# A change to a kernel

A Trainium2 kernel in Tile. Each change is traced through the code before it is run; then its result is given, and at the end why.

## The inputs

From the reference program:

~~~python
kernel_name = 'mk_gnn_resnorm_d1_gnn_r8_608c05'
~~~

The reference program's inputs, by name, type and shape:

~~~text
x: float32 [6250, 256]
src: int32 [200000]
dst: int32 [200000]
L0_gnn_W_gc: float32 [256, 256]
L0_gnn_b_gc: float32 [256]
L0_gnn_W_res: float32 [256, 256]
L0_gnn_b_res: float32 [256]
L0_gnn_Wg: float32 [256, 64]
L0_gnn_bg: float32 [64]
L0_gnn_w1: float32 [64, 256, 512]
L0_gnn_b1: float32 [64, 512]
L0_gnn_w2: float32 [64, 512, 256]
L0_gnn_b2: float32 [64, 256]
L0_gnn_gamma: float32 [256]
L0_gnn_beta: float32 [256]
~~~

## The kernel

This version passes the check below. Parts that the changes do not touch are left out, as marked.

~~~python
from contextlib import ExitStack
import concourse.bass as bass
import concourse.tile as tile
from concourse import mybir
from concourse.bass import ds
from concourse.masks import make_identity
from concourse._compat import with_exitstack
F32 = mybir.dt.float32
F32R = mybir.dt.float32r
BF16 = mybir.dt.bfloat16
FP16 = mybir.dt.float16
I32 = mybir.dt.int32
# ... lines 13 to 16 left out
PSUM = bass.MemoryType.PSUM
DRAM = bass.MemoryType.DRAM
# ... lines 19 to 22 left out
N = 6250
TP = 125
NT = N // TP
D = 256
H = 512
E = 64
# ... lines 29 to 34 left out
WIN = 128
ACW = N + WIN
PAD = 16384
FAR = float(1 << 20)
# ... lines 39 to 44 left out
SIZES = ((2, 416), (5, 384), (7, 320), (12, 288), (22, 256), (31, 224), (40, 192), (46, 160), (64, 128))
FIRST = max(s for r, s in SIZES)
MOST = -(-FIRST // 128)
HAVE = [max(r for r, s in SIZES if s > 128 * k) for k in range(1, MOST)]
ENDS = [r + sum(min(r, h) for h in HAVE) for r in HAVE]
# ... lines 50 to 56 stand in the diff
    return r + sum(min(r, h) for h in HAVE), 1 + sum(r < h for h in HAVE), next(s for a, s in SIZES if r < a)
SYNCED = mybir.DependencyInfo(mybir.DependencyClass.Sync, mybir.DependencyReason.DATA)
def _node(g):
    return N * min(1.0, g * 128 / NE) ** 2
def _plan():
    def density(g):
        return NE / (2.0 * (N * max(_node(g), 0.5)) ** 0.5)
# ... lines 64 to 98 left out
DENSE, GATHER, DENSE_PE = _plan()
GD = GATHER[0][0]
ND = len(DENSE)
# ... lines 102 to 110 left out
def gnn_moe_kernel(ctx, tc, x_in, src, dst, bases, nexts, firsts, parts, lasts, W_gc, b_gc, W_res, b_res, Wg, bg, w1, b1, w2, b2,
                   gamma, beta, out):
    nc = tc.nc
    V, S, G, T = nc.vector, nc.scalar, nc.gpsimd, nc.tensor
    def floor_div(o, v, by):
        V.tensor_scalar(o, v, 1.0 / by, 0.5 / by - 0.5, op0=ALU.mult, op1=ALU.add)
        V.tensor_scalar(o, o, MAGIC, MAGIC, op0=ALU.add, op1=ALU.subtract)
    def node_rows(ap, t0, n):
        return ap[t0 * TP:(t0 + n) * TP, :].rearrange("(t p) d -> p t d", p=TP)
    def node_dma(eng, to_sbuf, tile_ap, rows):
        for a, b in ((0, 112), (112, TP)):
            if to_sbuf:
                eng.dma_start(out=tile_ap[a:b], in_=rows[a:b])
            else:
                eng.dma_start(out=rows[a:b], in_=tile_ap[a:b])
    def bcast_rows(ap, n):
        return ap.rearrange("(o d) -> o d", o=1).to_broadcast([n, ap.shape[0]])
    def f32(ap):
        return ap.bitcast(F32)
    dram = ctx.enter_context(tc.tile_pool(name="dram", bufs=1, space=DRAM))
# ... lines 131 to 139 stand in the diff
    iota_f = const.tile([128, 128], F32, name="iota_f")
    G.iota(iota_f, pattern=[[1, 128]], base=0, channel_multiplier=0,
           allow_small_or_imprecise_dtypes=True)
    iota_h = const.tile([128, 512], FP16, name="iota_h")
    for k in range(4):
        V.tensor_scalar(iota_h[:, k * 128:(k + 1) * 128], iota_f, float(k * 128), None, op0=ALU.add)
    iota_2 = const.tile([128, 128, 2], BF16, name="iota_2")
    V.tensor_copy(iota_2, iota_f[:, :, None].to_broadcast([128, 128, 2]))
    pidx = const.tile([128, 1], F32, name="pidx")
    G.iota(pidx, pattern=[[0, 1]], base=0, channel_multiplier=1,
# ... lines 150 to 152 left out
    ones = const.tile([128, 128], F32, name="ones")
    V.memset(ones, 1.0)
# ... lines 155 to 158 left out
    bsum = const.tile([TP, D], F32, name="bsum")
    wgate = const.tile([128, 2, E], F32, name="wgate")
    bgate = const.tile([TP, E], F32, name="bgate")
    with tc.tile_pool(name="edges", bufs=1) as ep, ExitStack() as later:
# ... lines 163 to 174 left out
        some = ep.tile([1, 1], I32, name="some")
# ... lines 176 to 185 left out
        with tc.tile_pool(name="deg", bufs=1) as dp, tc.tile_pool(name="hot", bufs=2) as hp, \
                tc.tile_pool(name="ld", bufs=2) as ld, \
                tc.tile_pool(name="ps_deg", bufs=1, space=PSUM) as ps_deg, \
                tc.tile_pool(name="ps_a", bufs=2, space=PSUM) as ps_a:
# ... lines 190 to 197 left out
            part = dp.tile([128, 2, ND], F32, name="part")
# ... lines 199 to 227 left out
            away = dp.tile([128, 2, ND], F32, name="away")
# ... lines 229 to 231 left out
            zeros = dp.tile([128, D + 2], F32, name="zeros")
# ... lines 233 to 297 left out
            held = ps_deg.tile([128, ND], F32, name="held")
            def turned(t):
                pt = ps_a.tile([128, 2, TP], F32, name="pt")
                for k in range(2):
                    T.transpose(pt[:, k, :], state[t - t % 2][:, t % 2, k * 128:(k + 1) * 128], ident[:TP, :TP])
                load(t + 4)
                state["fT", t] = ld.tile([128, 2, TP], F32, name="fT")
                S.copy(state["fT", t], pt)
            def project(t):
                pr = ps_a.tile([TP, 2 * D], F32, name="pr")
                for k in range(2):
                    T.matmul(pr, state["fT", t][:, k, :], wcat[:, k, :], start=(k == 0), stop=(k == 1))
# ... lines 310 to 312 left out
                S.copy(hx[:, t % 2, :], pr)
                if t % 2:
                    node_dma(nc.sync, False, hx[:, :, D:], node_rows(r_dram, t - 1, 2))
                    node_dma(nc.sync, True, f32(hrow[:, t - 1:t + 1, D:2 * D]), hx[:, :, :D])
            dstf = dp.tile([128, NGR], F32, name="dstf", tag="dst")
# ... lines 318 to 327 stand in the diff
                hot_hi = hp.tile([128, CG // 2, NT, 2], BF16, name="hot_hi")
                hot_pairs(hot_hi, hi_b, c0, CG, NT)
                hot_lo = hp.tile([128, CG // 2, 128, 2], BF16, name="hot_lo")
                hot_pairs(hot_lo, *((lo_b, c0) if c0 < LG else (lo_t, c0 - LG)), CG, 128)
                if i == 2:
                    split(HEAD, NGR)
                    G.tensor_tensor(following[:, :GD], following[:, :GD], key[:, :GD], ALU.subtract)
# ... lines 335 to 337 left out
                if i >= 8:
# ... lines 339 to 342 left out
                    if 1 <= c <= ND:
                        T.matmul(held[:, c - 1:c], at_or_past[c - 1], ones_b[:, :1], start=True, stop=True)
                    if c == ND:
                        placed()
                turned(i + 1)
                for c in range(CG):
                    r = c % 2
# ... lines 350 to 360 stand in the diff
                    nc.scalar.dma_start(out=z_dram[6272:ACW, :], in_=zeros[:ACW - 6272, :])
                if i % 6 == 0 and 6 <= i <= 42:
                    r = i // 6 * 7
                    nc.scalar.dma_start(out=z_dram[0:6272, :].rearrange("(p r) d -> p r d", p=128)[:, r - 7:r, :],
                                        in_=zeros[:, None, :].to_broadcast([128, 7, D + 2]))
# ... lines 366 to 368 left out
            S.activation(mis[:, NGU:], dstf[:, NGU:], AF.Copy)
# ... lines 370 to 373 left out
            pd = ps_a.tile([TP, 128], F32, name="pd", tag="pt")
            T.transpose(pd, dsb[:, :TP], ident)
# ... lines 376 to 379 left out
            V.tensor_tensor(kd, dstf[:, :GD], key[:, :GD], ALU.subtract)
# ... lines 381 to 451 left out
        with tc.tile_pool(name="cnt", bufs=1) as cp, tc.tile_pool(name="rows", bufs=1) as rp, \
                tc.tile_pool(name="res", bufs=1) as rsp, \
                tc.tile_pool(name="hotg", bufs=2) as hg, \
                tc.tile_pool(name="hotc", bufs=2) as hc, tc.tile_pool(name="xs", bufs=1) as xs, \
                tc.tile_pool(name="ps_c", bufs=4, space=PSUM) as ps_c, \
                tc.tile_pool(name="ps_s", bufs=1, space=PSUM) as ps_s, \
                tc.tile_pool(name="ps_g", bufs=2, space=PSUM) as ps_g:
# ... lines 459 to 465 left out
            def fetch(r, idx):
                G.indirect_dma_start(out=f32(r[:, :2 * D]), out_offset=None, in_=h_dram[:, :],
                                     in_offset=bass.IndirectOffsetOnAxis(ap=idx, axis=0))
# ... lines 469 to 471 left out
            def rows_of(col, name):
                to = rsp.tile([WIN, WIN], F32, name=name)
# ... lines 474 to 502 left out
            def count(g):
                c, j, i = groups[g]
                g0, k, w, n = DENSE[c]
                if i == 0:
                    live["pc"] = ps_c.tile([128, 512], F32, name="pc")
                r = g % PAIRS
                pc = live["pc"][:, :NT * w]
# ... lines 510 to 520 left out
            def multiply(c, t):
# ... lines 522 to 524 left out
                if t == 25:
                    to = rsp.tile([128, WIN], F32, name="to")
                    V.tensor_scalar(to, iota_f, spos[:, c:c + 1], okc[:, c:c + 1], op0=ALU.is_equal,
                                    op1=ALU.mult)
                    live["to"] = to
                    if c:
                        live["over"] = rows_of(c, "overd")
                if t == NT - 1:
                    sums = rsp.tile([128, D + 2], F32, name="sums")
                    S.copy(sums, sm)
                    live["sums"] = sums
            def spread(c):
                pw = banks[c % 2][:, :D + 2]
                T.matmul(pw, live["to"], live["sums"], start=True, stop=(c == 0))
                if c:
                    T.matmul(pw, live["over"], ends_met["dense"], start=False, stop=(c < ND - 1))
                if c == ND - 1:
                    T.matmul(pw, rows_of(ND, "overd"), ends_met["gather"], start=False, stop=True)
                ends_met["dense"] = sums_done(pw, c)
            made = {"below": 0, "above": NT, "gathered": len(GATHER)}
            def x_load(rows_z, rows_r, n):
                z = xs.tile([TP, 2, D + 2], F32, name="z")
                xr = xs.tile([TP, 2, D], F32, name="xr2")
# ... lines 548 to 554 stand in the diff
                S.activation(s_in[:, :n], s_in[:, :n], AF.Sqrt)
                V.reciprocal(s_in[:, :n], s_in[:, :n])
                for u in range(n):
# ... lines 558 to 563 stand in the diff
                        T.transpose(bank[:, (2 * u + k) * TP:(2 * u + k + 1) * TP], xr[:, u, k * 128:(k + 1) * 128],
                                    ident[:TP, :TP])
                xT = xs.tile([128, 4 * TP], F32, name="xT", bufs=1)
                S.copy(xT[:, :2 * n * TP], bank[:, :2 * n * TP])
                return xT
            def x_logits(bank, xT, n):
                for u in range(n):
                    for k in range(2):
                        T.matmul(bank[:TP, u * E:(u + 1) * E], xT[:, (2 * u + k) * TP:(2 * u + k + 1) * TP],
                                 wgate[:, k, :], start=(k == 0), stop=(k == 1))
            def x_top(bank, n, to, toi):
                logit = xs.tile([TP, 2, E], F32, name="logit", bufs=1)
                V.tensor_tensor(logit[:, :n, :], bank[:TP, :n * E].rearrange("p (t e) -> p t e", t=n),
                                bgate[:, None, :].to_broadcast([TP, n, E]), ALU.add)
                best = xs.tile([TP, 2, 8], F32, name="best")
                besti = xs.tile([TP, 2, 8], U32, name="besti")
# ... lines 580 to 582 left out
                V.tensor_copy(to, best[:, :n, :2])
                V.tensor_copy(toi, besti[:, :n, :2])
            def x_next(c):
# ... lines 586 to 589 left out
                elif made["above"] - above >= 2:
# ... lines 591 to 594 left out
                live["x"] = (t0, *x_load(node_rows(z_dram, t0, 2), node_rows(r_dram, t0, 2), 2))
            def x_step(c, t):
                bank = banks[(c + 1) % 2]
                twice = c >= ND - 2
# ... lines 599 to 605 stand in the diff
                        live["xT"] = (now[0], x_turn(bank, now[2], 2))
                    if c and (c, t) != (ND - 1, 38):
                        x_next(c)
                if u == (14 if twice else 22) and "xT" in live:
# ... lines 610 to 639 left out
            rows = [(i, g) for i, (g0, k) in reversed(list(enumerate(GATHER))) for g in range(g0, g0 + k)]
# ... lines 641 to 688 left out
            ge = later.enter_context(tc.tile_pool(name="gen", bufs=1))
# ... lines 690 to 692 left out
            with tc.For_i(0, n_groups, 1) as gi:
# ... lines 694 to 720 left out
                n_win = nc.values_load(numi, min_val=0, max_val=N // WIN + 1,
                                       skip_runtime_bounds_check_because="counted from the node numbers")
                with tc.For_i(0, n_win, 1):
                    at = ge.tile([128, 1], F32, name="at")
                    V.tensor_sub(at, ends[:, 0:1], start)
# ... lines 726 to 730 left out
                    V.tensor_scalar(hot, iota_f, at, None, op0=ALU.is_equal)
                    add_rows(pg, ring[0], hot, True, True)
                    res = rsp.tile([WIN, D + 2], F32, name="res_e", tag="sums")
                    S.copy(res, pg)
                    add_to_nodes(res, zi)
                    V.tensor_scalar(start, start, float(WIN), None, op0=ALU.add)
            with tc.For_i(0, NT, 1) as ti:
# ... lines 738 to 744 stand in the diff
                x_top(banks[1], 1, most, mosti)
                V.tensor_copy(top[:, ds(ti, 1), :], most)
                V.tensor_copy(topi[:, ds(ti, 1), :], mosti)
# ... lines 748 to 759 stand in the diff
    tile_b = rpool.tile([TP, NT], BF16, name="tile_b")
    digit = rpool.tile([TP, 2], F32, name="digit")
    past = rpool.tile([TP, 2, NT], F32, name="past")
    blk = rpool.tile([TP, 2, NT], F32, name="blk")
    inb = rpool.tile([TP, 2, NT], BF16, name="inb")
    valid = rpool.tile([TP, 2, NT], F32, name="valid")
    first_of = rpool.tile([TP, E], F32, name="first_of")
    dump8 = rpool.tile([128, FULL], F32, name="dump8")
    rtp = tc.tile_pool(name="rt", bufs=1)
    rt = rtp.__enter__()
    iota_e = rt.tile([TP, E, NT], BF16, name="iota_e")
    G.tensor_copy(iota_e, iota_f[:TP, :E, None].to_broadcast([TP, E, NT]))
    going = rt.tile([TP, E, NT], BF16, name="going")
    G.memset(going, 1.0)
    G.memset(going[:, :, 0:1], 0.0)
# ... lines 775 to 785 stand in the diff
        G.tensor_scalar(first_of[:, h:], first_of[:, h:], float(h), None, op0=ALU.add)
    lower = rt.tile([E, E], F32, name="lower")
    G.tensor_scalar(lower, iota_f[:E, :E], pidx[:E], None, op0=ALU.is_lt)
    number = rt.tile([E, 128], F32, name="number")
    G.tensor_copy(number, pidx[:E].to_broadcast([E, 128]))
    falls = rt.tile([E, 2, len(SIZES)], F32, name="falls")
    for k, (r, s) in enumerate(SIZES):
        G.memset(falls[:, 0, k:k + 1], float(r))
        G.memset(falls[:, 1, k:k + 1], float(s - SIZES[k + 1][1] if k + 1 < len(SIZES) else s))
    step_b = rt.tile([1, TP], BF16, name="step_b")
    G.memset(step_b, STEP)
    with tc.tile_pool(name="xw", bufs=1) as xw, tc.tile_pool(name="xl", bufs=3) as xl, \
            tc.tile_pool(name="xt", bufs=4) as xt, \
            tc.tile_pool(name="ps_x", bufs=3, space=PSUM) as ps_x:
        b1row = xw.tile([E, H], F32, name="b1row")
        turned = {}
# ... lines 802 to 808 stand in the diff
            pl = turned["pl"]
            for k in range(2):
                T.matmul(pl[:, t - ta, :], turned[t][:, k, :], wgate[:, k, :], start=(k == 0), stop=(k == 1))
        ta, tb = left_over
# ... lines 813 to 838 stand in the diff
            for t in range(max(ta, tb - 2), tb):
                route(t)
            logit = xt.tile([TP, tb - ta, E], F32, name="logit")
            V.tensor_tensor(logit, turned["pl"], bgate[:, None, :].to_broadcast([TP, tb - ta, E]), ALU.add)
            best = xt.tile([TP, tb - ta, 8], F32, name="best")
            besti = xt.tile([TP, tb - ta, 8], U32, name="besti")
            for t in range(ta, tb):
                V.max(out=best[:, t - ta, :], in_=logit[:, t - ta, :])
                V.max_index(out=besti[:, t - ta, :], in_max=best[:, t - ta, :], in_values=logit[:, t - ta, :])
# ... lines 848 to 860 stand in the diff
            S.copy(b1T[:, k, :], pb)
    with tc.using_default_side("right"):
        wp = ctx.enter_context(tc.tile_pool(name="wt", bufs=3))
        gx = ctx.enter_context(tc.tile_pool(name="gx", bufs=8))
# ... lines 865 to 867 left out
    def in_order(ins):
        if not as_written:
            tc.keep_in_program_order(ins)
    def first_weights(at):
        er = nc.values_load(at, engines=(SP_E, DVE_E), min_val=0, max_val=E - 1,
                            skip_runtime_bounds_check_because="an expert")
        w1s = wp.tile([128, 2, H], F32, name="w1s")
        in_order(nc.sync.dma_start(out=w1s, in_=w1v[ds(er, 1)].rearrange("o p k h -> (o p) k h")))
        b1c = gx.tile([128, 4], F32, name="b1c", bufs=4)
        V.tensor_copy(b1c, b1T[:, :, ds(er, 1)].rearrange("p c o -> p (c o)"))
        return w1s, b1c
    def second_weights(at):
        er = nc.values_load(at, engines=(SP_E,), min_val=0, max_val=E - 1,
                            skip_runtime_bounds_check_because="an expert")
        w2s = wp.tile([128, 4, D], F32, name="w2s")
        b2s = wp.tile([128, D], F32, name="b2s")
        in_order(nc.sync.dma_start(out=w2s, in_=w2v[ds(er, 1)].rearrange("o p k d -> (o p) k d")))
        in_order(nc.sync.dma_start(out=b2s, in_=b2[ds(er, 1), :].to_broadcast([128, D])))
        return w2s, b2s
    ex = rt.tile([TP, 2, NT], F32, name="ex")
    V.tensor_copy(ex, topi[:, :, 0:2].rearrange("p t j -> p j t"))
    exb = rt.tile([TP, 2, NT], BF16, name="exb")
    V.tensor_copy(exb, ex)
    pick = []
    for j in range(2):
        o = rt.tile([TP, E, NT], BF16, name=f"pick{j}")
        V.tensor_tensor(o, exb[:, j, None, :].to_broadcast([TP, E, NT]), iota_e, ALU.is_equal)
        pick.append(o)
    both = rt.tile([TP, E, NT], BF16, name="both")
    V.tensor_add(both, pick[0], pick[1])
    incl = rt.tile([TP, E, NT], BF16, name="incl")
    V.tensor_tensor_scan(incl.rearrange("p e t -> p (e t)"), going.rearrange("p e t -> p (e t)"),
                         both.rearrange("p e t -> p (e t)"), 0.0, op0=ALU.mult, op1=ALU.add)
    g2 = rt.tile([TP, NT], F32, name="g2")
    V.tensor_sub(g2, top[:, :, 1], top[:, :, 0])
    S.activation(g2, g2, AF.Exp)
# ... lines 904 to 911 stand in the diff
        cps = ps_r.tile([128, 3, E], F32, name="cps")
        T.matmul(cps[:TP, 0, :], ones_b[:TP, :TP], incl[:, :, NT - 1], start=True, stop=True)
        cnt = rt.tile([TP, E], F32, name="cnt")
        V.tensor_copy(cnt, cps[:TP, 0, :])
        scr = rt.tile([TP, E], F32, name="scr")
        own = rt.tile([E, 1], F32, name="own")
        V.scalar_tensor_tensor(scr[:E], cnt[:E], 1.0, ident[:E, :E], op0=ALU.mult, op1=ALU.mult, accum_out=own)
        more_of = rt.tile([E, 1], F32, name="more_of")
        V.scalar_tensor_tensor(scr[:E], cnt[:E], own, ones[:E, :E], op0=ALU.is_gt, op1=ALU.mult, accum_out=more_of)
        place = rt.tile([E, 1], F32, name="place")
        V.scalar_tensor_tensor(scr[:E], cnt[:E], own, lower, op0=ALU.is_equal, op1=ALU.mult, accum_out=place)
        V.tensor_add(place, place, more_of)
        first_b = rt.tile([E, 1], F32, name="first_b")
        for k, h in enumerate(HAVE):
            V.scalar_tensor_tensor(first_b, place, float(h), first_b if k else place, op0=ALU.min, op1=ALU.add)
        T.transpose(cps[:, 1, :], first_b.to_broadcast([E, 128]), ident[:E, :E])
        at_place = rt.tile([E, E], F32, name="at_place")
        V.tensor_scalar(at_place, iota_f[:E, :E], place, None, op0=ALU.is_equal)
        T.matmul(cps[:, 2, :], number, at_place, start=True, stop=True)
# ... lines 931 to 951 left out
    turns = [r for _, r in sorted(((r - a + 0.5) / (b - a), r) for a, b in kinds for r in range(a, b))]
    firsts_of, seconds_of = [], []
    for k, r in enumerate(turns[:3]):
        firsts_of.append(first_weights(order[0:1, r:r + 1]))
        if k < 2:
            seconds_of.append(second_weights(order[0:1, r:r + 1]))
    floor_div(past, both_r, STEP)
    rank = rt.tile([TP, 2, NT], F32, name="rank")
    V.scalar_tensor_tensor(rank, past, -float(STEP), both_r, op0=ALU.mult, op1=ALU.add)
    floor_div(blk, rank, 128)
    V.scalar_tensor_tensor(inb, blk, -128.0, rank, op0=ALU.mult, op1=ALU.add)
    lack = rt.tile([TP, 2, NT], F32, name="lack")
    for k, c in enumerate(ENDS):
        V.scalar_tensor_tensor(lack, past, float(c), lack if k else blk, op0=ALU.is_ge, op1=ALU.add)
    col = rt.tile([TP, 2, NT], F32, name="col")
    V.scalar_tensor_tensor(col, past, 1.0, blk, op0=ALU.add, op1=ALU.add)
    V.scalar_tensor_tensor(col, lack, float(MOST), col, op0=ALU.is_lt, op1=ALU.mult)
# ... lines 969 to 974 stand in the diff
            for j in range(2):
                shape = [TP, TB // 2, 128, 2]
                q = pool.tile(shape, BF16, name="q")
                V.tensor_tensor(q, inb[:, j, t0:t0 + TB].rearrange("p (c r) -> p c r", r=2)[:, :, None, :]
                                .to_broadcast(shape), iota_2[:TP, None, :, :].to_broadcast(shape), ALU.is_equal)
                q_p = pool.tile(shape, BF16, name="q_p")
                S.activation(q_p, q, AF.Copy, scale=digit[:, j:j + 1])
                q_t = pool.tile(shape, BF16, name="q_t")
                V.tensor_tensor(q_t, q, tile_b[:, t0:t0 + TB].rearrange("p (c r) -> p c r", r=2)[:, :, None, :]
                                .to_broadcast(shape), ALU.mult)
                shape = [TP, TB // 2, n, 2]
                cols = pool.tile(shape, BF16, name="cols")
                V.tensor_tensor(cols, blk_b[:, j, t0:t0 + TB].rearrange("p (c r) -> p c r", r=2)[:, :, None, :]
                                .to_broadcast(shape), iota_2[:TP, None, :n, :].to_broadcast(shape), ALU.is_equal)
                for i in range(TB):
                    t = t0 + i
# ... lines 991 to 997 stand in the diff
        V.scalar_tensor_tensor(idf, id_t, float(2 * TP), idp, op0=ALU.mult, op1=ALU.add)
# ... lines 999 to 1014 stand in the diff
    rtp.__exit__(None, None, None)
    fpool = ctx.enter_context(tc.tile_pool(name="fpool", bufs=1))
    fb = fpool.tile([TP, NT, D], F32, name="fb")
    gam = fpool.tile([TP, D], F32, name="gam")
    nc.scalar.dma_start(out=gam, in_=bcast_rows(gamma, TP))
    bet = fpool.tile([TP, D], F32, name="bet")
    nc.scalar.dma_start(out=bet, in_=bcast_rows(beta, TP))
    with tc.tile_pool(name="ex", bufs=2) as xp, \
# ... lines 1023 to 1040 stand in the diff
                return tc.keep_in_program_order(w) if really else w
            return start
        def rows_in(idc, m, static=True):
# ... lines 1044 to 1055 stand in the diff
                for kk in range(2):
# ... lines 1057 to 1064 stand in the diff
                for kk in range(2):
# ... lines 1066 to 1073 stand in the diff
                for c in range(4):
                    T.matmul(py[:n], hT[:, c, k * 128:k * 128 + n], w2s[:, c, :], start=(c == 0),
# ... lines 1076 to 1100 stand in the diff
                    ahead(e)
                if 0 <= e < E - EARLY:
                    rows.append(rows_in(columns(ids, e + EARLY), slots_of_turn[e + EARLY]))
                first, second = [], []
                if e + 1 < E:
# ... lines 1106 to 1119 stand in the diff
                if e % 4 == 1 and e > 4 and e // 4 * 4 - 4 < NT:
                    t0 = e // 4 * 4 - 4
                    n = min(4, NT - t0)
                    G.tensor_tensor(fb[:, t0:t0 + n, :], fb[:, t0:t0 + n, :],
                                    bet[:, None, :].to_broadcast([TP, n, D]), ALU.add)
        def ahead(e):
            if e % 4 == 2:
                t0 = e // 4 * 4
                n = min(4, NT - t0)
                if n > 0:
                    for a, b in ((0, 112), (112, TP)):
                        nc.sync.dma_start(out=fb[a:b, t0:t0 + n, :], in_=node_rows(x_in, t0, n)[a:b])
            if e + 2 < E:
                seconds_of.append(second_weights(order[0:1, turns[e + 2]:turns[e + 2] + 1]))
            if e + 3 < E:
                firsts_of.append(first_weights(order[0:1, turns[e + 3]:turns[e + 3] + 1]))
        with tc.manual_schedule(engines={PE_E, ACT_E, DVE_E, SP_E}):
            as_written.append(True)
            slotted()
            as_written.clear()
        n_left = nc.values_load(nleft, min_val=0, max_val=1,
                                skip_runtime_bounds_check_because="a flag")
        with tc.For_i(0, n_left, 1), tc.tile_pool(name="all", bufs=1) as ap:
# ... lines 1143 to 1149 stand in the diff
                id_t = ps_h.tile([128, FIRST], F32, name="id_h", tag="ph")[:, :FULL]
                id_p = ps_y.tile([128, D], F32, name="id_y", tag="py")[:, :FULL]
# ... lines 1152 to 1166 stand in the diff
        V.memset(eps, LN_EPS)
# ... lines 1168 to 1186 stand in the diff
        V.tensor_mul(msq, mean, mean)
        scale = fp.tile([TP, D], F32, name="scale")
        V.scalar_tensor_tensor(scale, pv, 1.0 / N, msq, op0=ALU.mult, op1=ALU.subtract)
        V.tensor_scalar(scale, scale, 0.0, BN_EPS, op0=ALU.max, op1=ALU.add)
        S.activation(scale, scale, AF.Sqrt)
        V.reciprocal(scale, scale)
        V.tensor_mul(scale, scale, gam)
        less = fp.tile([TP, D], F32, name="less")
        V.tensor_mul(less, mean, scale)
        part = {}
        groups, t0 = [], 0
        for n in [1, 2, 3] + [5] * ((NT - 10) // 5) + [3, 1]:
            groups.append((t0, n))
            t0 += n
        assert t0 == NT
        def scaled(t0, n):
            xs, fs = x[:, t0:t0 + n, :], fb[:, t0:t0 + n, :]
            V.tensor_tensor(xs, xs, scale[:, None, :].to_broadcast([TP, n, D]), ALU.mult)
            V.tensor_tensor(fs, fs, less[:, None, :].to_broadcast([TP, n, D]), ALU.subtract)
        def sums(t0, n):
# ... lines 1207 to 1212 left out
        def squares(t0, n):
            ssq = fl.tile([TP, 5], F32, name="ssq", bufs=3)
            for t in range(n):
                sq = fl.tile([TP, D], F32, name="sq2")
                S.activation(sq, x[:, t0 + t, :], AF.Square, bias=part[t0][:, t:t + 1],
                             accum_out=ssq[:, t:t + 1])
# ... lines 1219 to 1237 left out
def kernel(**inputs):
# ... lines 1239 to 1245 left out
    def put(name, a):
        arrays[f"in_{name}_dram"] = a
        args.append(nc.dram_tensor(f"in_{name}_dram", a.shape, _mybir.dt.from_np(a.dtype), kind="ExternalInput").ap())
# ... lines 1249 to 1278 left out
~~~

## The check

Each version is built for the chip and then run in the instruction-level simulator with its race detector on. The run must end, and the outputs must be finite and agree with the reference within bounds. A version can fail by a data race, a semaphore race, a deadlock, NaN or inf, wrong values, a read of memory that it has not written, or a refusal by the build. The simulator fills memory that was never written with NaN and refuses most reads of bytes that still belong to an earlier tile. Tile gives a tile its slot at its first write; tiles of one tag take their slots in the order in which the code first writes them, while other ready work may be reordered; a deadlock over slots is found when the kernel is built. The race detector takes semaphore waits and drains, with what follows from them, as order. Queue order serves between TensorE's matmuls and transposes, except in the row-tile case below; on another engine it does not order a compute instruction's write after an earlier compute instruction's read, whatever the distance. It also counts as data races, when nothing orders them, two engines on one PSUM bank and 32-partition quadrant, reads included; two matmuls from different row tiles of one tiling mode into one bank and quadrant; and two Pool instructions in which different Q7 cores both read or both write the same 16 partitions, the cores being counted from each operand's start partition. A wait on an engine's compute instruction covers its earlier compute instructions. Most reads of SBUF or PSUM bytes last written under another tensor's name are refused, padding included.

## Change 1, to the kernel above

~~~diff
--- before.py
+++ after.py
@@ -50,7 +50,7 @@
 COLS = E + sum(HAVE)
 FULL = CAP // 128
 STEP = 16384.0
-AHEAD = 4
+DUMPS = 8
 EARLY = 4
 OPENING = 40
 def _place(r):
@@ -131,9 +131,10 @@
     h_dram = dram.tile([N + 1, 2 * D], F32, name="h_dram")
     z_dram = dram.tile([ACW, D + 2], F32, name="z_dram")
     r_dram = dram.tile([N, D], F32, name="r_dram")
-    x_dram = dram.tile([N, D], F32, name="x_dram")
+    x_dram = dram.tile([N, D + 2], F32, name="x_dram")
+    x_only, g_only = x_dram[:, :D], x_dram[:, D:]
     mis_dram = dram.tile([128, NGR], F32, name="mis_dram")
-    y_dram = dram.tile([2 * N + 128 * COLS, D], F32, name="y_dram")
+    y_dram = dram.tile([N + 128 * DUMPS, D], F32, name="y_dram")
     const = ctx.enter_context(tc.tile_pool(name="const", bufs=1))
     ident = const.tile([128, 128], F32, name="ident")
     make_identity(nc, ident)
@@ -318,10 +319,6 @@
             mis = dp.tile([128, NGR], FP16, name="mis")
             off = [(S.activation, (mis[:, g0:g0 + k], dstf[:, g0:g0 + k], AF.Identity), neg[:, c:c + 1])
                    for c, (g0, k) in enumerate([(g0, k * n) for g0, k, w, n in DENSE] + GATHER)]
-            YR = 2 * N // 128
-            def zero_rows(r, n):
-                nc.sync.dma_start(out=y_dram[0:128 * YR, :].rearrange("(p r) d -> p r d", p=128)[:, r:r + n, :],
-                                  in_=zeros[:, None, :D].to_broadcast([128, n, D]))
             turned(0)
             for i in range(NGR // CG):
                 c0 = i * CG
@@ -350,11 +347,9 @@
                     T.matmul(degp[64 * r:64 * r + NT, :], hot_hi[:, c // 2, :, r],
                              hot_lo[:, c // 2, :, r], start=(c0 + c < 2), stop=(c0 + c >= NGR - 2))
                 project(i)
-                if i < YR // 2:
-                    zero_rows(2 * i, 2)
-                if i == 48:
-                    zero_rows(YR - 1, 1)
-                    nc.sync.dma_start(out=y_dram[128 * YR:2 * N, :], in_=zeros[:2 * N - 128 * YR, :D])
+                if i == 44:
+                    nc.sync.dma_start(out=y_dram[N:, :].rearrange("(p r) d -> p r d", p=128),
+                                      in_=zeros[:, None, :D].to_broadcast([128, DUMPS, D]))
                 if i == 6:
                     for k in range(2):
                         nc.scalar.dma_start(out=h_dram[N:N + 1, k * D:(k + 1) * D], in_=zeros[0:1, :D])
@@ -548,7 +543,7 @@
                 node_dma(nc.sync, True, z[:, :n, :], rows_z)
                 node_dma(nc.sync, True, xr[:, :n, :], rows_r)
                 return z, xr
-            def x_make(z, xr, n, rows_x):
+            def x_make(z, xr, n, rows_x, rows_y):
                 V.tensor_tensor(xr[:, :n, :], xr[:, :n, :], bsum[:, None, :].to_broadcast([TP, n, D]), ALU.add)
                 s_in = xs.tile([TP, 2], F32, name="s_in")
                 V.tensor_scalar_max(s_in[:, :n], z[:, :n, D], 1.0)
@@ -558,6 +553,7 @@
                     V.scalar_tensor_tensor(xr[:, u, :], z[:, u, :D], s_in[:, u:u + 1], xr[:, u, :],
                                            op0=ALU.mult, op1=ALU.add)
                 node_dma(nc.sync, False, xr[:, :n, :], rows_x)
+                node_dma(nc.sync, False, xr[:, :n, :], rows_y)
             def x_turn(bank, xr, n):
                 for u in range(n):
                     for k in range(2):
@@ -599,7 +595,7 @@
                 u = (t - 10) % 18 if twice else t - 10
                 if u == 0 and "x" in live:
                     t0, z, xr = live["x"]
-                    x_make(z, xr, 2, node_rows(x_dram, t0, 2))
+                    x_make(z, xr, 2, node_rows(x_only, t0, 2), node_rows(y_dram, t0, 2))
                 if u == 10:
                     now = live.pop("x", None)
                     if now:
@@ -738,7 +734,7 @@
                 def rows_at(ap):
                     return ap[0:N, :].rearrange("(t p) d -> t p d", p=TP)[ds(ti, 1)].rearrange("t p d -> p t d")
                 z, xr = x_load(rows_at(z_dram), rows_at(r_dram), 1)
-                x_make(z, xr, 1, rows_at(x_dram))
+                x_make(z, xr, 1, rows_at(x_only), rows_at(y_dram))
                 x_logits(banks[1], x_turn(banks[0], xr, 1), 1)
                 most = ge.tile([TP, 1, 2], F32, name="most")
                 mosti = ge.tile([TP, 1, 2], U32, name="mosti")
@@ -748,12 +744,11 @@
             later.close()
             left_over = (made["below"], made["above"])
     b1T = ctx.enter_context(tc.tile_pool(name="b1pool", bufs=1)).tile([128, 4, E], F32, name="b1T")
-    xpool = ctx.enter_context(tc.tile_pool(name="xpool", bufs=1))
-    x = xpool.tile([TP, NT, D], F32, name="x")
     rpool = ctx.enter_context(tc.tile_pool(name="route", bufs=1))
     ids = rpool.tile([128, COLS], I32, name="ids")
     dest = rpool.tile([128, COLS], I32, name="dest")
-    gates = rpool.tile([TP, 2, NT], F32, name="gates")
+    part = rpool.tile([128, COLS, 2], F32, name="part")
+    unplaced = rpool.tile([TP, 2, NT], F32, name="unplaced")
     c0 = rpool.tile([TP, D], F32, name="c0")
     order = rpool.tile([1, E], I32, name="order")
     nleft = rpool.tile([1, 1], I32, name="nleft")
@@ -775,11 +770,12 @@
     G.tensor_copy(tile_b, iota_f[:TP, :NT])
     for j in range(2):
         G.tensor_scalar(digit[:, j:j + 1], pidx[:TP], 2.0, float(j + 1), op0=ALU.mult, op1=ALU.add)
-    dump = rt.tile([128, COLS], F32, name="dump")
-    G.iota(dump, pattern=[[128, COLS]], base=2 * N + 1, channel_multiplier=1,
+    dump = rt.tile([128, 128 // DUMPS, DUMPS], F32, name="dump")
+    G.iota(dump, pattern=[[0, 128 // DUMPS], [128, DUMPS]], base=N, channel_multiplier=1,
            allow_small_or_imprecise_dtypes=True)
+    dump = dump.rearrange("p a b -> p (a b)")
     G.tensor_copy(dump8, dump[:, :FULL])
-    assert COLS <= 128
+    assert COLS <= 128 and FULL <= DUMPS and MOST <= DUMPS
     G.tensor_copy(first_of, iota_f[:TP, :E])
     for h in HAVE:
         G.tensor_tensor(first_of[:, :h], first_of[:, :h], iota_f[:TP, :h], ALU.add)
@@ -802,7 +798,7 @@
         def turn(t):
             pt = ps_x.tile([128, 2, TP], F32, name="ptx")
             for k in range(2):
-                T.transpose(pt[:, k, :], x[:, t, k * 128:(k + 1) * 128], ident[:TP, :TP])
+                T.transpose(pt[:, k, :], x[:, t - ta, k * 128:(k + 1) * 128], ident[:TP, :TP])
             turned[t] = xt.tile([128, 2, TP], F32, name="xT")
             S.copy(turned[t], pt)
         def route(t):
@@ -813,26 +809,27 @@
         p0 = ps_x.tile([TP, D], F32, name="p0", bufs=1)
         assert tb - ta <= 8
         turned["pl"] = ps_x.tile([TP, tb - ta, E], F32, name="pl")
+        x = xw.tile([TP, tb - ta, D], F32, name="x")
         with tc.manual_schedule():
             sums = {}
             for t0 in range(ta, tb, 2):
                 n = min(2, tb - t0)
                 z = xl.tile([TP, 2, D + 2], F32, name="z")
                 node_dma(nc.sync, True, z[:, :n, :], node_rows(z_dram, t0, n))
-                node_dma(nc.sync, True, x[:, t0:t0 + n, :], node_rows(r_dram, t0, n))
+                node_dma(nc.sync, True, x[:, t0 - ta:t0 - ta + n, :], node_rows(r_dram, t0, n))
                 sums[t0] = z
             nc.sync.dma_start(out=b1row, in_=b1)
             for t0, z in sums.items():
                 n = min(2, tb - t0)
-                V.tensor_tensor(x[:, t0:t0 + n, :], x[:, t0:t0 + n, :], bsum[:, None, :].to_broadcast([TP, n, D]),
-                                ALU.add)
+                xs = x[:, t0 - ta:t0 - ta + n, :]
+                V.tensor_tensor(xs, xs, bsum[:, None, :].to_broadcast([TP, n, D]), ALU.add)
                 s_in = xl.tile([TP, 2], F32, name="s_in")
                 V.tensor_scalar_max(s_in[:, :n], z[:, :n, D], 1.0)
                 S.activation(s_in[:, :n], s_in[:, :n], AF.Sqrt)
                 V.reciprocal(s_in[:, :n], s_in[:, :n])
                 for t in range(t0, t0 + n):
-                    V.scalar_tensor_tensor(x[:, t, :], z[:, t - t0, :D], s_in[:, t - t0:t - t0 + 1], x[:, t, :],
-                                           op0=ALU.mult, op1=ALU.add)
+                    V.scalar_tensor_tensor(x[:, t - ta, :], z[:, t - t0, :D], s_in[:, t - t0:t - t0 + 1],
+                                           x[:, t - ta, :], op0=ALU.mult, op1=ALU.add)
                     turn(t)
                     if t > ta + 1:
                         route(t - 2)
@@ -848,13 +845,10 @@
             V.tensor_copy(top[:, ta:tb, :], best[:, :, :2])
             V.tensor_copy(topi[:, ta:tb, :], besti[:, :, :2])
             for t in range(ta, tb):
-                T.matmul(p0, ones[:TP, :TP], x[:, t, :], start=(t == ta), stop=(t == tb - 1))
+                T.matmul(p0, ones[:TP, :TP], x[:, t - ta, :], start=(t == ta), stop=(t == tb - 1))
             S.activation(c0, p0, AF.Copy, scale=1.0 / ((tb - ta) * TP))
-            node_dma(nc.sync, False, x[:, ta:tb, :], node_rows(x_dram, ta, tb - ta))
-            for a, b in ((0, ta), (tb, NT)):
-                for t0 in range(a, b, 10):
-                    n = min(10, b - t0)
-                    node_dma(nc.sync, True, x[:, t0:t0 + n, :], node_rows(x_dram, t0, n))
+            for rows in (x_only, y_dram):
+                node_dma(nc.sync, False, x, node_rows(rows, ta, tb - ta))
         for k in range(4):
             pb = ps_x.tile([128, E], F32, name="pb", tag="pl")
             T.transpose(pb, b1row[:, k * 128:(k + 1) * 128], ident[:E, :E])
@@ -904,8 +898,10 @@
     g1 = rt.tile([TP, NT], F32, name="g1")
     V.tensor_scalar(g1, g2, 1.0, None, op0=ALU.add)
     V.reciprocal(g1, g1)
-    V.tensor_mul(gates[:, 1, :], g2, g1)
-    V.tensor_copy(gates[:, 0, :], g1)
+    gates = rt.tile([TP, NT, 2], F32, name="gates")
+    V.tensor_mul(gates[:, :, 1], g2, g1)
+    V.tensor_copy(gates[:, :, 0], g1)
+    node_dma(nc.scalar, False, gates, node_rows(g_only, 0, NT))
     both_r = rt.tile([TP, 2, NT], F32, name="both_r")
     EC = 10
     with tc.tile_pool(name="ps_r", bufs=1, space=PSUM) as ps_r:
@@ -969,6 +965,7 @@
     blk_b = rt.tile([TP, 2, NT], BF16, name="blk_b")
     V.tensor_scalar(blk_b, col, -1.0, None, op0=ALU.add)
     V.tensor_scalar(valid, rank, float(CAP), None, op0=ALU.is_lt)
+    V.scalar_tensor_tensor(unplaced, col, 0.0, valid, op0=ALU.is_equal, op1=ALU.mult)
     TB = 10
     def table(pool, id_t, id_p, blk_b, n):
         for t0 in range(0, NT, TB):
@@ -991,7 +988,7 @@
                     edge = dict(start=(t == 0 and j == 0), stop=(t == NT - 1 and j == 1))
                     T.matmul(id_t, q_t[:, i // 2, :, i % 2], cols[:, i // 2, :, i % 2], **edge)
                     T.matmul(id_p, q_p[:, i // 2, :, i % 2], cols[:, i // 2, :, i % 2], **edge)
-    def tokens(pool, id_t, id_p, dump, n, ids, dest):
+    def tokens(pool, id_t, id_p, dump, n, ids, dest, part):
         idp = pool.tile([128, n], F32, name="idp")
         S.copy(idp, id_p)
         idf = pool.tile([128, n], F32, name="idf")
@@ -999,16 +996,19 @@
         V.tensor_scalar(idp, idf, -1.0, 0.0, op0=ALU.add, op1=ALU.max)
         floor_div(idp, idp, 2)
         V.tensor_copy(ids, idp)
-        V.scalar_tensor_tensor(idp, idf, 0.0, dump, op0=ALU.is_equal, op1=ALU.mult)
-        V.scalar_tensor_tensor(dest, idf, -1.0, idp, op0=ALU.add, op1=ALU.add)
+        away = pool.tile([128, n], F32, name="away")
+        V.scalar_tensor_tensor(away, idf, 0.0, dump, op0=ALU.is_equal, op1=ALU.mult)
+        V.tensor_tensor(dest, away, idp, ALU.add)
+        V.scalar_tensor_tensor(idf, idp, -2.0, idf, op0=ALU.mult, op1=ALU.add)
+        for j in range(2):
+            V.tensor_scalar(part[:, :, j], idf, float(j + 1), None, op0=ALU.is_equal)
     with tc.tile_pool(name="rt2", bufs=2) as rt2, \
             tc.tile_pool(name="ps_id", bufs=1, space=PSUM) as ps_id, \
             tc.tile_pool(name="ps_l", bufs=1, space=PSUM) as ps_l:
         id_t = ps_id.tile([128, COLS], F32, name="id_t")
         id_p = ps_id.tile([128, COLS], F32, name="id_p")
         table(rt2, id_t, id_p, blk_b, COLS)
-        V.tensor_mul(gates, gates, valid)
-        tokens(rt, id_t, id_p, dump, COLS, ids, dest)
+        tokens(rt, id_t, id_p, dump[:, :COLS], COLS, ids, dest, part)
         pn = ps_l.tile([128, 1], F32, name="pn")
         T.matmul(pn, ones[:E], over, start=True, stop=True)
         V.tensor_scalar(nleft, pn[0:1, :], 0.0, None, op0=ALU.is_gt)
@@ -1023,18 +1023,16 @@
             tc.tile_pool(name="ps_t", bufs=1, space=PSUM) as ps_t, \
             tc.tile_pool(name="ps_h", bufs=4, space=PSUM) as ps_h, \
             tc.tile_pool(name="ps_y", bufs=2, space=PSUM) as ps_y:
-        written = []
-        def free_of_last(w):
-            written.append(w)
-            n = len(written)
-            last = n == COLS
-            if n > AHEAD and not last:
-                for u in written[-AHEAD:-1]:
-                    tc.declare_no_dep(w, u, reason="different rows of y_dram")
-                tc.add_manual_dep(w, written[-AHEAD - 1].name, SYNCED, reason="the fourth write before")
-            if last:
-                for u in written[-AHEAD - 1:-1]:
-                    tc.add_manual_dep(w, u.name, SYNCED, reason="all writes before")
+        written = [[], []]
+        def free_of_own(w, k, last):
+            if k == 0:
+                written.append([])
+            if not last:
+                for u in written[-1]:
+                    tc.declare_no_dep(w, u, reason="an expert's rows are those of different tokens")
+            for u in written[-2]:
+                tc.add_manual_dep(w, u.name, SYNCED, reason="sums of the expert before")
+            written[-1].append(w)
         def kept(really):
             def start(**kw):
                 w = G.indirect_dma_start(**kw)
@@ -1044,12 +1042,19 @@
             xgs = []
             for k, at in enumerate(idc):
                 n = min(128, m - k * 128)
-                xg = gx.tile([128, D], F32, name="xg")
+                xg = gx.tile([128, D + 2], F32, name="xg")
                 kept(static)(out=xg[:n], out_offset=None, in_=x_dram[:, :],
                              in_offset=bass.IndirectOffsetOnAxis(ap=at[:n], axis=0))
                 xgs.append(xg)
             return xgs
-        def turned_in(xgs, m):
+        def turned_in(xgs, m, parts):
+            gts = []
+            for k, xg in enumerate(xgs):
+                n = min(128, m - k * 128)
+                gt = gx.tile([128, 3], F32, name="gt", bufs=16)
+                V.scalar_tensor_tensor(gt[:n, 1:], xg[:n, D:], 1.0, parts[k][:n], op0=ALU.mult, op1=ALU.mult,
+                                       accum_out=gt[:n, 0:1])
+                gts.append(gt)
             pt = ps_t.tile([128, 2, 512], F32, name="pte")
             for k, xg in enumerate(xgs):
                 n = min(128, m - k * 128)
@@ -1057,8 +1062,9 @@
                     T.transpose(pt[:, kk, k * 128:k * 128 + n], xg[:n, kk * 128:(kk + 1) * 128], ident[:n, :n])
             xgT = xp.tile([128, 2, FIRST], F32, name="xgT")
             V.tensor_copy(xgT[:, :, :m], pt[:, :, :m])
-            return xgT
-        def first_layer(w1s, b1_e, xgT, m):
+            return xgT, gts
+        def first_layer(w1s, b1_e, turned, m):
+            xgT, gts = turned
             hT = xp.tile([128, 4, FIRST], F32, name="hT")
             def piece(c):
                 ph = ps_h.tile([128, FIRST], F32, name="ph")
@@ -1066,8 +1072,9 @@
                     T.matmul(ph[:, :m], w1s[:, kk, c * 128:(c + 1) * 128], xgT[:, kk, :m], start=(kk == 0),
                              stop=(kk == 1))
                 S.activation(hT[:, c, :m], ph[:, :m], AF.Gelu, bias=b1_e[:, c:c + 1])
-            return hT, [lambda c=c: piece(c) for c in range(4)]
-        def second_layer(w2s, b2s, hT, to, m, static):
+            return (hT, gts), [lambda c=c: piece(c) for c in range(4)]
+        def second_layer(w2s, b2s, hidden, to, m, static, last=False):
+            hT, gts = hidden
             def block(k):
                 n = min(128, m - k * 128)
                 py = ps_y.tile([128, D], F32, name="py")
@@ -1076,25 +1083,29 @@
                              stop=(c == 3))
                 ys = xp.tile([128, D], F32, name="ys", bufs=6)
                 V.tensor_add(ys[:n], py[:n], b2s[:n])
+                V.tensor_scalar(ys[:n], ys[:n], gts[k][:n, 0:1], None, op0=ALU.mult)
                 w = kept(k == 0 and static)(out=y_dram[:, :],
                                          out_offset=bass.IndirectOffsetOnAxis(ap=to[k][:n], axis=0),
-                                         in_=ys[:n], in_offset=None)
+                                         in_=ys[:n], in_offset=None, compute_op=ALU.add)
                 if static:
-                    free_of_last(w.ins)
+                    free_of_own(w.ins, k, last and k == len(to) - 1)
             return [lambda k=k: block(k) for k in range(len(to))]
-        def expert(at, idc, to, m):
+        def expert(at, idc, to, parts, m):
             w1s, b1_e = first_weights(at)
             w2s, b2s = second_weights(at)
-            hT, pieces = first_layer(w1s, b1_e, turned_in(rows_in(idc, m, False), m), m)
+            hT, pieces = first_layer(w1s, b1_e, turned_in(rows_in(idc, m, False), m, parts), m)
             for run in pieces + second_layer(w2s, b2s, hT, to, m, False):
                 run()
         def columns(tab, e):
             c, n, m = _place(turns[e])
             return [tab[:, c + k:c + k + 1] for k in range(n)]
+        def parts_of(e):
+            c, n, m = _place(turns[e])
+            return [part[:, c + k, :] for k in range(n)]
         slots_of_turn = [_place(r)[2] for r in turns]
         def slotted():
             rows = [rows_in(columns(ids, e), slots_of_turn[e]) for e in range(EARLY)]
-            xgTs = [turned_in(rows[0], slots_of_turn[0])]
+            xgTs = [turned_in(rows[0], slots_of_turn[0], parts_of(0))]
             hTs = []
             for e in range(-1, E):
                 if e >= 0:
@@ -1106,14 +1117,11 @@
                     hT, first = first_layer(*firsts_of[e + 1], xgTs[e + 1], slots_of_turn[e + 1])
                     hTs.append(hT)
                 if e >= 0:
-                    second = second_layer(*seconds_of[e], hTs[e], columns(dest, e), slots_of_turn[e], True)
+                    second = second_layer(*seconds_of[e], hTs[e], columns(dest, e), slots_of_turn[e], True, e == E - 1)
                 for run in first[:2]:
                     run()
                 if e + 2 < E:
-                    xgTs.append(turned_in(rows[e + 2], slots_of_turn[e + 2]))
-                if e % 4 == 0 and e < NT:
-                    xs = x[:, e:min(e + 4, NT), :]
-                    V.tensor_tensor(xs, xs, c0[:, None, :].to_broadcast([TP, min(4, NT - e), D]), ALU.subtract)
+                    xgTs.append(turned_in(rows[e + 2], slots_of_turn[e + 2], parts_of(e + 2)))
                 for k in range(4):
                     for run in second[k:k + 1] + first[2 + k:3 + k]:
                         run()
@@ -1143,7 +1151,7 @@
             with tc.For_i(0, E, 1) as r:
                 mine = ap.tile([TP, 2, NT], F32, name="mine")
                 V.tensor_scalar(mine, past, first_of[:, ds(r, 1)], None, op0=ALU.is_equal)
-                V.tensor_mul(mine, mine, valid)
+                V.tensor_mul(mine, mine, unplaced)
                 V.scalar_tensor_tensor(mine, blk, 1.0, mine, op0=ALU.add, op1=ALU.mult)
                 mine_b = ap.tile([TP, 2, NT], BF16, name="mine_b")
                 V.tensor_scalar(mine_b, mine, -1.0, None, op0=ALU.add)
@@ -1152,15 +1160,17 @@
                 table(ap, id_t, id_p, mine_b, FULL)
                 ids8 = ap.tile([128, FULL], I32, name="ids8")
                 dest8 = ap.tile([128, FULL], I32, name="dest8")
-                tokens(ap, id_t, id_p, dump8, FULL, ids8, dest8)
+                part8 = ap.tile([128, FULL, 2], F32, name="part8")
+                tokens(ap, id_t, id_p, dump8, FULL, ids8, dest8, part8)
                 with tc.For_i(0, FULL, 1) as i:
                     idc = xp.tile([128, 1], I32, name="idc")
                     V.tensor_copy(idc, ids8[:, ds(i, 1)])
                     to = xp.tile([128, 1], I32, name="toc")
                     V.tensor_copy(to, dest8[:, ds(i, 1)])
-                    expert(order[0:1, ds(r, 1)], [idc], [to], 128)
-    y_rows = y_dram[0:2 * N, :].rearrange("(n j) d -> n (j d)", j=2)
-    with tc.tile_pool(name="fin", bufs=1) as fp, tc.tile_pool(name="gat", bufs=8) as gp, \
+                    pc = xp.tile([128, 2], F32, name="partc")
+                    V.tensor_copy(pc, part8[:, ds(i, 1), :].rearrange("p o j -> p (o j)"))
+                    expert(order[0:1, ds(r, 1)], [idc], [to], [pc], 128)
+    with tc.tile_pool(name="fin", bufs=1) as fp, \
             tc.tile_pool(name="fl", bufs=2) as fl, \
             tc.tile_pool(name="ps_m", bufs=1, space=PSUM) as ps_m, tc.manual_schedule():
         eps = fp.tile([TP, 2], F32, name="eps")
@@ -1168,19 +1178,27 @@
         S.activation(eps[:, 1:2], eps[:, 0:1], AF.Sqrt)
         pm = ps_m.tile([TP, D], F32, name="pm")
         pv = ps_m.tile([TP, D], F32, name="pv")
+        x = fp.tile([TP, NT, D], F32, name="x")
+        acc = fp.tile([TP, 2, D], F32, name="acc")
         for t0 in range(0, NT, 2):
-            yr = gp.tile([TP, 2, 2, D], F32, name="yr")
-            node_dma(nc.sync, True, yr.rearrange("p t j d -> p t (j d)"), node_rows(y_rows, t0, 2))
-            for t in range(t0, t0 + 2):
-                for j in range(2):
-                    V.scalar_tensor_tensor(x[:, t, :], yr[:, t - t0, j, :], gates[:, j, t:t + 1], x[:, t, :],
-                                           op0=ALU.mult, op1=ALU.add)
+            node_dma(nc.sync, True, x[:, t0:t0 + 2, :], node_rows(y_dram, t0, 2))
+        for t0 in range(0, NT, 2):
+            xs = x[:, t0:t0 + 2, :]
+            V.tensor_tensor(xs, xs, c0[:, None, :].to_broadcast([TP, 2, D]), ALU.subtract)
+            if t0 % 6 == 4:
+                V.tensor_add(acc, x[:, 2:4, :] if t0 == 4 else acc, xs)
+            elif t0 % 6 == 2 and t0 > 2:
+                V.tensor_add(acc, acc, xs)
             sq = fl.tile([TP, 2, D], F32, name="sq", bufs=4)
-            S.activation(sq, x[:, t0:t0 + 2, :], AF.Square)
-            for t in range(t0, t0 + 2):
-                T.matmul(pm, ones[:TP, :TP], x[:, t, :], start=(t == 0), stop=(t == NT - 1))
+            S.activation(sq, xs, AF.Square)
+            if t0 % 6 == 0:
+                for t in range(t0, t0 + 2):
+                    T.matmul(pm, ones[:TP, :TP], x[:, t, :], start=(t == 0), stop=(t == NT - 1))
             for t in range(t0, t0 + 2):
                 T.matmul(pv, ones[:TP, :TP], sq[:, t - t0, :], start=(t == 0), stop=(t == NT - 1))
+            if t0 == NT - 4:
+                for u in range(2):
+                    T.matmul(pm, ones[:TP, :TP], acc[:, u, :], start=False, stop=False)
         mean = fp.tile([TP, D], F32, name="mean")
         V.tensor_scalar(mean, pm, 1.0 / N, None, op0=ALU.mult)
         msq = fp.tile([TP, D], F32, name="msq")
~~~

### Trace

1. The diff, in order.
 - `AHEAD` becomes `DUMPS = 8`.
 - `x_dram` widens to D+2 columns, with views `x_only` and `g_only`; `y_dram` shrinks to N+1024 rows.
 - `zero_rows` goes, and one zero DMA at `i == 44` fills the 1024 dump rows.
 - `x_make` also stores into `y_dram`.
 - `x` leaves `xpool`: a small `x` in `xw`, a full one in `fin`. New `part` and `unplaced`.
 - `dump` repeats with period 8.
 - `gates` becomes [TP, NT, 2] and is stored into `g_only`.
 - `tokens` yields a token row and `part`.
 - `free_of_own` replaces `free_of_last`.
 - Gathers carry gates, `gt` scales `ys`, and the scatter accumulates.
 - The fallback uses `unplaced`; the final part reads `y_dram`, subtracts `c0` and uses `acc`.

2. Is every byte of `y_dram` written before an accumulate reads it? The dump DMA covers `y_dram[N:, :]`: 1024 = 128 x 8 rows, from `zeros[:, None, :D]`. Rows 0..N-1 come from `x_make` in the unrolled steps or the `ti` loop, and rows of tiles ta..tb-1 from `for rows in (x_only, y_dram)`. The `ti` loop covers all NT tiles when it runs. These are the same places that filled `x_dram`, so coverage is equal.

3. Is `x_dram` complete for a 258-wide gather? Columns 0..255 come from `x_only`, 256..257 from `node_dma(nc.scalar, False, gates, node_rows(g_only, 0, NT))`, split 0..112 and 112..125, all 50 tiles. That line stands before the first `rows_in`, and Tile tracks the write against the gather. `xg` has D+2 columns, so shapes agree.

4. Index arithmetic. `digit` is 2p+j+1, so `idf` = 250t+2p+j+1. `idp` = floor((idf-1)/2) = 125t+p, the token. Example: t=3, p=7, j=1 gives idf 766, idp 382 = 375+7. For an empty slot idf=0, max(-1,0)=0, floor gives 0, and `away` = dump = 6250+128b+p; the largest is 6250+896+127 = 7273, inside 7274 rows. `idf` becomes idf-2*idp: j+1, or 0 when empty. `part` is thus one-hot or zero.

5. Duplicate rows in one accumulating DMA lose additions, the Trainium skill's DMA page says, and overlapping accumulates without a semaphore wait do too. Within a column the 128 dump rows differ by p. Within an expert the columns are c..c+n-1 with n at most 4, distinct modulo 8. Tokens occur once per expert, since the top two differ. So an expert's unordered writes are disjoint.

6. Order between experts. `written` starts `[[], []]`; expert 0 appends a list, so `written[-2]` is empty. Expert 1 waits on every write of expert 0 with `SYNCED`; a middle expert 30 waits on all of 29, which waited on all of 28. The final expert's last block skips `declare_no_dep`, so its automatic dependencies on siblings stand, and the last read follows. The order `turns` ends by the largest fraction; `kinds` is left out. All writes wait only on earlier work, so no cycle arises.

7. Slots. `gt` has 16 buffers; in iteration e, `turned_in(e+2)` precedes `second` of e, so at most three experts, 12 tiles, live. `xg` keeps 8; its release gains one DVE read that precedes the transposes in `turned_in`. That DVE read needs the gathers of e+2, issued earlier on Pool, and a `gt` slot. `ys` stays at 6. No deadlock here.

8. Operands of the `gt` op: `xg[:n, D:]` and `part[:, c + k, :][:n]`, both [n,2] at partition 0; output columns 1..2, accumulator column 0. The passing line for `own` uses the same multiply-multiply with a summing `accum_out`. Empty slots give 0 times a finite gate. `ys` is then scaled by `gts[k][:n, 0:1]`, a legal pointer scalar. The accumulating scatter is issued from Pool, where the skill requires it.

9. Names. `part = {}` comes after `slotted()`; `parts_of` reads the tile before. `xs` is rebound only after the `x_load` and `x_make` calls have been traced. `turn` uses `x` and `ta` after both are set. `first_layer` returns `(hT, gts)`, which `second_layer` unpacks. Whether left-out final lines use `gp` cannot be seen.

10. Final sums. t0=0,6,...,48 go straight to `pm`; 2 and 4 seed `acc`; 8,10,...,44,46 add to it. At t0=46 = NT-4 `acc` is multiplied with neither start nor stop; t=49 stops the group. Every tile counts once. `pm` and `pv` are separate tiles, hence separate banks. `c0` is subtracted exactly once.

11. Space: `x` (50 KiB) is gone from the middle phases and `yr` (8 x 4 KiB) from the last; `acc` adds 2 KiB. Growth elsewhere is small.

12. Fallback: does `unplaced` cover all rows the static part skipped? `col` is zero only when `lack` reaches `MOST`. For place 0 a slot is 416, yet column 3 exists for ranks 384..511; the static block runs n=32 rows. Ranks 416..511 have nonzero `col`, so `unplaced` is 0 and they would be lost, where the old fallback recomputed every valid row. This bites only if `nleft` is set, that is if a ranked count exceeds its slot. Slots total 13632 against 12500 assignments and fall with rank, apparently shaped to the load; the inputs are not printed, so overflow is not shown.

13. Weighing. The only fault found is step 12, conditional on an overflowing draw. The riskiest new access, the concurrent accumulating scatters, is closed by `tc.add_manual_dep(w, u.name, SYNCED, ...)` over `written[-2]` and by the period-8 dump. Forecast: the version should pass; if it does not, wrong values through the fallback are the likeliest failure.

Verdict before the run: it passes the check (chance of passing: 77 in 100).

### Result

The version passed the check.

## Why change 1 passed

A near version deadlocked:

~~~text
DeadlockException: Deadlock detected!
Tile gt_19621 (needed by I-19622, InstTensorScalarPtr from kernel.py::1055) is waiting for a slot of tag 'gt' (without tag= or offset=, a tile's tag is its name) of pool 'gx' (bufs=8); all of that tag's slots are held by gt_19478, gt_19480, gt_19551, gt_19553, gt_19555, gt_19557, gt_19617, gt_19619.
Tile xg_19855 (needed by I-19858, InstDMACopy from kernel.py::1038) is waiting for a slot of tag 'xg' (without tag= or offset=, a tile's tag is its name) of pool 'gx' (bufs=8); all of that tag's slots are held by xg_19465, xg_19534, xg_19538, xg_19604, xg_19680, xg_19684, xg_19775, xg_19851.
[cut]
~~~

From that version to this one:

~~~diff
--- before.py
+++ after.py
@@ -1052,5 +1052,5 @@
             for k, xg in enumerate(xgs):
                 n = min(128, m - k * 128)
-                gt = gx.tile([128, 3], F32, name="gt")
+                gt = gx.tile([128, 3], F32, name="gt", bufs=16)
                 V.scalar_tensor_tensor(gt[:n, 1:], xg[:n, D:], 1.0, parts[k][:n], op0=ALU.mult, op1=ALU.mult,
                                        accum_out=gt[:n, 0:1])
~~~

The place that decides between the two versions is the new tag `gt`. Each tile is first written in `turned_in` and last read in `block` by `V.tensor_scalar(ys[:n], ys[:n], gts[k][:n, 0:1], None, op0=ALU.mult)`. In trip e, `turned_in(rows[e + 2], ...)` stands before the `second` blocks of e, so the tiles of e, e+1 and e+2 are live together. DVE is in `tc.manual_schedule`, so those releasing reads cannot move ahead of the waiting write.

`SIZES` gives two experts four tiles, ten three, thirty-four two and eighteen one. Three in a row therefore need at most 4+4+3 = 11, and `bufs=16` holds them.

With pool `gx`'s own eight slots the message shows the shortage: I-19622 needs a ninth `gt`. The ids of the eight holders fall into groups of two, four and two, and gt_19621 is likely the third tile of that last expert. The reads that would free the two oldest tiles lie later on DVE, behind the blocked write.

The `xg` line in the message is likely a consequence: `xg` is released by the reads in `turned_in`, which had stopped, and its eight slots are unchanged in the passing version. The rule, that a tile takes its slot at its first write and the build refuses a cycle, comes from the checker's terms and this message.

On a chip. No chip run of this version is shown, and a pass in the simulator leaves that open.

The trace in hindsight. The forecast was right. Step 7 decided it: it ordered `turned_in(e+2)` before `second` of e and bounded the live `gt` tiles by 12 against 16; the counts in `SIZES` tighten that bound to 11, and the largest count in the actual order is not shown, since `kinds` is left out. 

Step 12 raised a second fault, and the passing version has it as far as printed lines show: `unplaced` needs `col` to be zero, yet ranks 416..511 of a four-column expert get a nonzero `col` while the static block runs 32 rows. The lines that form `both_r` and `over` are left out. Whether the fallback ran is not shown, so the pass leaves that doubt open. The pass does settle slots, build and accumulate order for this input. Step 9 left `gp` in unseen lines; the build closes it.

To carry over. When a change to a software-pipelined, manually scheduled loop adds a tile per block, count the tiles live between its first write and its last read over every stage in flight, using the largest consecutive block counts, and compare with the `bufs` of its tag: the tile's own `bufs=` if given, else the pool's.
